# A change to a kernel

A Trainium2 kernel in raw Bass. Each change is traced through the code before it is run; then its result is given, and at the end why.

## The inputs

From the reference program:

~~~python
kernel_name = 'mk_flamingo_gated_d2_seqx_r4_b24d50'
~~~

The reference program's inputs, by name, type and shape:

~~~text
x: float32 [8, 112, 1024]
ctx_4096: float32 [8, 375, 1024]
g_xattn: float32 [2]
g_ffn: float32 [2]
L0_xattn_Wq: float32 [1024, 4096]
L0_xattn_Wk: float32 [1024, 1024]
L0_xattn_Wv: float32 [1024, 1024]
L0_xattn_Wo: float32 [4096, 1024]
L0_xattn_q_norm_w: float32 [128]
L0_xattn_k_norm_w: float32 [128]
L0_ffn_weight: float32 [1024, 1024]
L1_xattn_Wq: float32 [1536, 1024]
L1_xattn_Wk: float32 [384, 1024]
L1_xattn_Wv: float32 [384, 1024]
L1_xattn_Wo: float32 [1024, 1536]
L1_ffn_A: float32 [8, 16, 1024]
L1_ffn_B: float32 [8, 1024, 16]
L1_ffn_Wr: float32 [8, 1024]
L1_ffn_br: float32 [8]
~~~

## The kernel

This version passes the check below. Parts that the changes do not touch are left out, as marked.

~~~python
from collections import namedtuple
from contextlib import ExitStack
import math
import numpy as np
import concourse.bass as bass
from concourse import mybir
F32 = mybir.dt.float32
F32R = mybir.dt.float32r
ACT = mybir.ActivationFunctionType
ALU = mybir.AluOpType
AX = mybir.AxisListType
BATCH, QLEN, HID = 8, 112, 1024
CTX = 375
# ... lines 14 to 16 left out
P = 128
TT = TOKENS // P
KS = HID // P
CT = 3
CR = CTX // CT
# ... lines 22 to 24 left out
BANK = 512
# ... lines 26 to 35 left out
    for _ in program:
# ... lines 37 to 46 left out
def flamingo(nc, x, ctx4096, g_xattn, g_ffn, wq0, wk0, wv0, wo0, qw0, kw0, wffn0,
# ... lines 48 to 50 left out
    def sem(name):
        in_use.append(nc.alloc_semaphore(name=name))
# ... lines 53 to 61 left out
    def dram(name, shape, dt=F32):
        return nc.dram_tensor(name, shape, dt, kind="Internal").ap()
# ... lines 64 to 72 left out
    with stack:
        ident = sb(stack, "ident", [P, P])
# ... lines 75 to 80 left out
        def first_layer():
            D, CW = L0.d, L0.cw
            NX = (BATCH * CTX + P - 1) // P
            NT = NX + TT
            NP = (NT + 1) // 2
            NQ = L0.kvh
            NJ = 7
            HK = KS // 2
# ... lines 89 to 95 left out
            xin = at("p0_xin", [P, 2, HID], F32, X0 + 16384)
# ... lines 97 to 104 left out
            xf = [at("p0_xf0", [P, 2, KS, P], F32, R2 + 40960), at("p0_xf1", [P, 2, KS, P], F32, X0 + 16384)]
# ... lines 106 to 123 left out
            xb, tb = pb[5:7], pb[7]
            qy, qt = pb[5:7], [pb[7], pb[4]]
            c_loaded, c_made, gated = sem("c_loaded"), sem("c_made"), sem("gated")
            xin_loaded, xf_loaded, v_stored, q_stored = ([sem(f"p0_{n}{p}") for p in range(2)] for n in ("xl", "xfl", "vst", "qst"))
            raw_loaded, bg_loaded, bg_stored = ([sem(f"p0_{n}{r}") for r in range(4)] for n in ("rawl", "bgl", "bgs"))
            quad_loaded = [sem(f"p0_quad{r}") for r in range(4)]
            ws_loaded = [sem(f"p0_wsl{j}") for j in range(NJ)]
            bg_summed, padded, xt_stored, k_stored = sem("p0_bgsum"), sem("p0_pad"), sem("p0_xtst"), sem("p0_kst")
            w_sum_dve, w_sum_pool, w_hi, w_lo_dve, w_lo_pool = (sem(f"p0_{n}") for n in ("wsumd", "wsump", "whi", "wlod", "wlop"))
            x_turned, x_copied, x_summed, x_hi, x_lo, x_lo_pool = (sem(f"p0_{n}") for n in ("xturn", "xcopy", "xsum", "xhi", "xlo", "xlop"))
            y_done, c_set, c_add = (sem(f"p0_{n}") for n in ("ydone", "cset", "cadd"))
            squared, summed, rooted, inverted, normed = (sem(f"p0_{n}") for n in ("sq_s", "sum_s", "root_s", "inv_s", "norm_s"))
            k_turned, k_staged = sem("p0_kturn"), sem("p0_kstaged")
            l_stats, l_mv, l_sd, l_rstd, l_shift, l_done = (sem(f"p0_{n}") for n in ("lst", "lmv", "lsd", "lrstd", "lshift", "ldone"))
            xq_loaded = [sem(f"p0_xql{i}") for i in range(4)]
            xq_hi, xq_lo = sem("p0_xqhi"), sem("p0_xqlo")
            q_ready, q_normed, q_turned, q_staged = (sem(f"p0_{n}") for n in ("qready", "qnorm", "qturn", "qstaged"))
# ... lines 141 to 147 stand in the diff
            ALONE = {1: ((0, 0), (0, 1), ALU.add), 2: (0, 0), 3: (0, 0), 6: (0, 1)}
            W_SUM = {2: ((0, 0), (1, 1), ALU.add), 3: ((0, 1), (1, 1), ALU.subtract), 4: ((1, 0), (0, 0), ALU.subtract),
                     5: ((0, 0), (0, 1), ALU.add), 6: ((1, 0), (1, 1), ALU.add)}
            W_PLAIN = {0: (0, 0), 1: (1, 1)}
# ... lines 152 to 177 stand in the diff
                    for p in range(NP):
                        yield from pair(w, p)
            def pair(w, p):
                nw, np = (w, p + 1) if p + 1 < NP else (w + 1, 0)
                js = list(steps(p))
                slots = {j: [] for j in js}
                after = {j: js[min(m + 1, len(js) - 1)] for m, j in enumerate(js)}
                if nw < 2:
# ... lines 186 to 192 stand in the diff
                        slots[after[at_j]].append(("XL", nw, np, i))
# ... lines 194 to 200 stand in the diff
                            slots[j + 1].insert(0, ("M", p, c))
                        slots[6].append(("K", p, 1))
                        slots[6].append(("N", p, 0))
                    else:
                        slots[3].insert(0, ("N", p, 1))
# ... lines 206 to 241 stand in the diff
            assert all(y_at[e] == n for e, n in made.items())
            sum_at = {e[1:]: n for n, e in enumerate(e for e in order if e[0] == "XH" and summing(e[2], e[3]))}
            low_dve = {e[1:]: n for n, e in enumerate(e for e in order if e[0] == "XL" and e[3] not in (3, 4))}
            low_pool = {e[1:]: n for n, e in enumerate(e for e in order if e[0] == "XL" and e[3] in (3, 4))}
            turn_at = {e[1:]: n for n, e in enumerate(e for e in order if e[0] == "X")}
            norm_at = {e[1:]: n for n, e in enumerate(e for e in order if e[0] == "N")}
            key_at = {e[1:]: n for n, e in enumerate(e for e in order if e[0] == "K")}
            lat_at = {e[1]: n for n, e in enumerate(e for e in order if e[0] == "L")}
            set_by, add_by = {}, {}
            for e in order:
                if e[0] == "E":
                    w, p, j = e[1:]
# ... lines 254 to 263 stand in the diff
                if j in (3, 4):
                    eng.wait_ge(x_lo_pool, low_pool[w, p, j] + 1)
                else:
                    eng.wait_ge(x_lo, low_dve[w, p, j] + 1)
# ... lines 268 to 273 stand in the diff
                eng.wait_ge(quad_loaded[QUAD[b]], 16)
                for k in range(HK):
                    eng.tensor_tensor(wr[j][:, 1, k, :], quads[QUAD[a]][:, k, :], quads[QUAD[b]][:, k, :], op).then_inc(signal, 1)
            def low_x(eng, signal, w, p, j):
                n = made[w, p, j]
                eng.wait_ge(x_hi, n + 1)
                if summing(p, j):
                    src = xr[:, n % 10, 1, :, :]
                else:
                    t, h = x_of(p, j)
                    src = xf[0 if w == 0 else p % 2][:, t, HK * h:HK * h + HK, :]
                eng.tensor_tensor(xs[:, n % 10, 1, :, :], src, f32(xs[:, n % 10, 0, :, :]), ALU.subtract).then_inc(signal, 1)
            def previous(w, p, back):
                p -= back
                return (w, p) if p >= 0 else (w - 1, p + NP) if w else None
# ... lines 289 to 295 stand in the diff
                eng.wait_ge(w_lo_pool, m * HK // 2)
            def wait_slab(eng, s):
                if s % 2:
                    eng.wait_ge(w_lo_pool, N_WK // 2 + s // 2 + 1)
                else:
                    eng.wait_ge(w_lo_dve, N_WK + N_WK // 2 + s // 2 + 1)
            def slab(s):
                return raw[:, s // 2 % 4, s % 2, :]
# ... lines 304 to 314 stand in the diff
                t = i - NX
                return kl_d[c * G:(c + 1) * G, :, t * P:(t + 1) * P].rearrange("g d s -> d g s")
            def v_target(i, c):
                cols = slice(c * CW, (c + 1) * CW)
                if i < NX:
                    return v_d[i * P:i * P + rows(i), cols]
                return vl_d[(i - NX) * P:(i - NX + 1) * P, cols]
            def v_stored_by(p):
                return 16 * sum(4 if late(m) else 2 for m in range(p % 2, p + 1, 2))
            class Room:
                @staticmethod
                def stored(sp):
                    sp.wait_ge(k_stored, 16 * N_KEY)
                    sp.wait_ge(v_stored[0], v_stored_by(NP - 2))
                    sp.wait_ge(v_stored[1], v_stored_by(NP - 1))
# ... lines 330 to 339 left out
                def room(pool):
                    pool.wait_ge(q_ready, 1)
                    pool.wait_ge(k_stored, 16 * N_KEY)
# ... lines 343 to 365 left out
            with nc.Block() as block:
                @block.sync
                def _(sp):
                    def load_x(i):
                        if i >= 2:
                            sp.wait_ge(x_turned, tiles_by(i - 2))
                        if i == NX - 1:
                            sp.wait_ge(padded, 2)
                        src = ctx_rows[i * P:i * P + rows(i), :] if i < NX else x_rows[(i - NX) * P:(i - NX + 1) * P, :]
                        sp.dma_start(xin[0:rows(i), i % 2, :], src).then_inc(xin_loaded[i % 2], 16)
                    def load_xf(p):
                        if p >= 2:
                            wait_pair(sp, 1, p - 2)
                        else:
                            wait_pair(sp, 0, NP - 1)
# ... lines 381 to 387 stand in the diff
                            for j in (0, 1):
# ... lines 389 to 393 left out
                    def load_sum(m):
                        j, k = B_SUMS[m]
                        if m < 4:
                            sp.wait_ge(w_lo_dve, N_WK)
                        else:
                            sp.wait_ge(bg_stored[m % 4], 16 * (m // 4))
                        for o, (h, c) in enumerate(W_SUM[j][0:2]):
                            sp.dma_start(raw[:, m % 4, o, :], wv0[h * BANK + k * P:h * BANK + (k + 1) * P, c * CW:(c + 1) * CW]).then_inc(bg_loaded[m % 4], 16)
                    def store_sum(m):
                        j, k = B_SUMS[m]
# ... lines 404 to 413 stand in the diff
                    sp.dma_start(kw[:], kw0.rearrange("(n a) -> n a", a=1)).then_inc(c_loaded, 16)
                    sp.dma_start(brb[:], br1.rearrange("(a n) -> a n", a=1).broadcast_to([P, 8])).then_inc(c_loaded, 16)
# ... lines 416 to 429 stand in the diff
                            sp.wait_ge(k_staged, key_at[p, c] + 1)
# ... lines 431 to 439 left out
                        elif e[0] == "E" and e[1] == 1 and e[3] >= 3:
# ... lines 441 to 445 left out
                        if e[0] == "E" and e[1:] == (0, 12, 6):
                            for r in range(4):
                                sp.wait_ge(bg_stored[r], 16 * (len(B_SUMS) // 4))
# ... lines 449 to 455 stand in the diff
                        if e[0] == "XH" and e[1] == 1 and e[3] == steps(e[2])[0]:
# ... lines 457 to 460 left out
                            elif p + 1 < NP:
                                load_xf(p + 1)
# ... lines 463 to 474 stand in the diff
                        q, t = n // TT, T_ORDER[n % TT]
# ... lines 476 to 490 left out
                    for c, w in enumerate((wk1, wv1)):
                        sp.dma_start(w1_raw[:, c], w.rearrange("(m p) k -> p m k", p=P)).then_inc(w1_loaded[c], 16)
                    for i in range(3):
                        sp.dma_start(xc_raw[:, i, 1, :, :], xT_d[i]).then_inc(xc_loaded[i], 16)
                @block.gpsimd
                def _(pool):
                    pool.memset(ident[:], 0.0).then_inc(c_made, 1)
# ... lines 498 to 500 left out
                    pool.affine_select(out=ident[:], in_=ident[:], compare_op=ALU.not_equal, fill=1.0,
                                       base=0, pattern=[[-1, P]], channel_multiplier=1).then_inc(c_made, 1)
                    def cut(s):
                        w, k = slab_to(s)
# ... lines 505 to 511 stand in the diff
                        elif e[0] == "XH" and summing(*e[2:]):
# ... lines 513 to 515 left out
                            if w == 0:
                                pool.wait_ge(x_copied, max(turn_at[p, q] for q in range(4 if late(p) else 2)
                                                           if x_turn_tile(q, not late(p)) in (a, b)) + 1)
                            else:
# ... lines 520 to 525 stand in the diff
                        elif e[0] == "B":
                            m = e[1] - 2
# ... lines 528 to 531 left out
                        elif e[0] == "WV":
                            j, m = e[1], V_ORDER.index(e[1])
# ... lines 534 to 540 stand in the diff
                            pool.memset(xin[64:P, (NX - 1) % 2, :], 0.0).then_inc(padded, 1)
                            pool.wait_ge(padded, 2)
                        elif e[0] == "WQ" and e[1] % 2:
# ... lines 544 to 546 left out
                    finish(att.gpsimd(pool))
                @block.tensor
# ... lines 549 to 564 stand in the diff
                        wait_x(pe, w, p, j)
                        back = previous(w, p, 1)
                        alone = not late(p)
                        if back is not None:
# ... lines 569 to 574 left out
                            else:
                                last_j = ends[{5: 3, 6: 4}.get(j, j)]
                                src = (pw, pp, last_j) if (pw, pp, last_j) in add_by else (pw, pp, 3)
                                pe.wait_ge(c_add, add_by[src])
                        if not alone and j == 5:
                            pe.wait_ge(c_add, add_by[w, p, 3])
# ... lines 581 to 589 stand in the diff
                        last.then_inc(y_done, 1)
                    def turn_k(p, c):
# ... lines 592 to 596 left out
                        for g in range(G):
                            last = pe.transpose(tb[:, g * P:g * P + r], cb[0:r, p % 2, c, g * D:(g + 1) * D], ident[0:r, 0:r])
                        last.then_inc(k_turned, 1)
                    def q_product(n):
                        q, t = n // TT, T_ORDER[n % TT]
                        if q == 0:
                            pe.wait_ge(xq_lo, n + 1)
                        if n == 0:
                            pe.wait_ge(k_staged, N_KEY)
                            pe.wait_ge(c_add, N_ADD)
                            pe.wait_ge(x_copied, len(turn_at))
# ... lines 608 to 610 left out
                        for k in range(KS):
                            if n % TT == 0:
                                wait_slab(pe, q * KS + k)
                            last = product(pe, qy[n % 2][:], xq[:, t, 0, k, :], xq[:, t, 1, k, :],
                                           w[:, 0, k, :], w[:, 1, k, :], k == 0, k == KS - 1)
                        last.then_inc(q_ready, 1)
                    def turn_q(n):
# ... lines 618 to 620 left out
                        for g in range(G):
                            last = pe.transpose(qt[n % 2][:, g * P:(g + 1) * P], qn[:, n % 2, g * D:(g + 1) * D], ident[:])
                        last.then_inc(q_turned, 1)
# ... lines 624 to 632 left out
                    for n in range(NQ * TT):
# ... lines 634 to 636 left out
                        if n == 52:
                            for _ in range(G):
# ... lines 639 to 643 left out
                def _(act):
                    def copy_x(p, q):
                        t, h = x_turn_tile(q, not late(p))
                        n = turn_at[p, q]
                        act.wait_ge(x_turned, n + 1)
                        if p:
                            wait_pair(act, 0, p - 1)
                            act.wait_ge(xt_stored, 16 * p)
                        act.activation(xf[0][:, t, HK * h:HK * h + HK, :], xb[n % 2][:].rearrange("p (m s) -> p m s", m=HK), ACT.Copy).then_inc(x_copied, 1)
                    def high_x(w, p, j):
# ... lines 654 to 659 stand in the diff
                        else:
                            t, h = x_of(p, j)
                            if w == 0:
                                act.wait_ge(x_copied, max(turn_at[p, q] for q in range(4 if late(p) else 2) if x_turn_tile(q, not late(p)) == (t, h)) + 1)
                            else:
                                act.wait_ge(xf_loaded[p % 2], 16 * (p // 2) + 16)
                            src = xf[0 if w == 0 else p % 2][:, t, HK * h:HK * h + HK, :]
                        act.activation(xs[:, n % 10, 0, :, :], src, ACT.Copy).then_inc(x_hi, 1)
                    def take(w, p, j):
                        if j >= 2:
                            return
                        act.wait_ge(y_done, y_at[w, p, j] + 1)
                        past = previous(w, p, 2)
                        for c, s in (((2, 1.0), (3, -1.0)) if j == 0 else ((1, 1.0), (0, -1.0))):
                            if past is not None:
                                pw, pp = past
                                if pw == 0:
                                    if (pp, c) in key_at:
                                        act.wait_ge(k_turned, key_at[pp, c] + 1)
                                else:
                                    act.wait_ge(v_stored[pp % 2], v_stored_by(pp))
                            elif w == 0 and p == 1:
# ... lines 682 to 689 stand in the diff
                        r = rows(quarter(c, p)[0])
                        act.wait_ge(c_add, add_by[0, p, {1: 3, 2: 4, 3: 5, 0: 6}[c]])
# ... lines 692 to 699 left out
                    def put_k(p, c):
                        r, n = rows(quarter(c, p)[0]), key_at[p, c]
                        act.wait_ge(k_turned, n + 1)
# ... lines 703 to 717 left out
                    def cut_w(s):
                        w, k = slab_to(s)
                        act.wait_ge(raw_loaded[s // 2 % 4], 16 * (s // 8) + 16)
                        if k == 0:
                            q = s // KS
                            if q == 0:
                                act.wait_ge(y_done, y_at[1, NP - 1, 1] + 1)
                            elif q == 1:
                                act.wait_ge(y_done, N_Y)
                            else:
                                act.wait_ge(q_ready, TT * (q - 1))
                        act.activation(w[:, 0, k, :], slab(s), ACT.Copy).then_inc(w_hi, 1)
# ... lines 730 to 740 left out
                    def put_q(n):
                        p = n % 2
                        act.wait_ge(q_turned, n + 1)
# ... lines 744 to 750 stand in the diff
                            copy_x(*e[1:])
                        elif e[0] == "XH":
                            high_x(*e[1:])
                        elif e[0] == "WK":
# ... lines 755 to 769 stand in the diff
                            act.wait_ge(c_loaded, 80)
# ... lines 771 to 773 left out
                        elif e[0] == "E":
# ... lines 775 to 777 left out
                        elif e[0] == "M":
                            root(*e[1:])
                        elif e[0] == "K":
# ... lines 781 to 806 left out
                def _(dve):
                    def take(w, p, j):
                        if not adds(p, j):
                            return
                        dve.wait_ge(y_done, y_at[w, p, j] + 1)
# ... lines 812 to 817 left out
                    def total(p, c):
# ... lines 819 to 823 left out
                        dve.tensor_reduce(inv[0:r, n % 4, :], sq[0:r, :].rearrange("p (g d) -> p g d", g=G), AX.X, ALU.add).then_inc(summed, 1)
# ... lines 825 to 832 left out
                    def layer_norm(t):
# ... lines 834 to 837 left out
                        dve.wait_ge(xin_loaded[i % 2], 16 * (i // 2) + 16)
                        for h in range(2):
                            dve.bn_stats(stats[:, p, h, :], xin[:, i % 2, h * BANK:(h + 1) * BANK]).then_inc(l_stats, 1)
# ... lines 841 to 850 left out
                    def cut_w(s):
                        w, k = slab_to(s)
                        dve.wait_ge(w_hi, 2 * N_WK + s + 1)
                        dve.tensor_tensor(w[:, 1, k, :], slab(s), f32(w[:, 0, k, :]), ALU.subtract).then_inc(w_lo_dve, 1)
# ... lines 855 to 858 left out
                    def norm_q(n):
# ... lines 860 to 863 left out
                        dve.tensor_reduce(q_inv[:, p, :], q_sq[:].rearrange("p (g d) -> p g d", g=G), AX.X, ALU.add).then_inc(summed, 1)
# ... lines 865 to 871 left out
                                          q_inv[:, p, :].unsqueeze(2).broadcast_to([P, G, D]), ALU.mult).then_inc(q_normed, 1)
# ... lines 873 to 883 stand in the diff
                            j, m = e[1], V_ORDER.index(e[1])
                            for k in range(0, HK, 2):
                                dve.wait_ge(w_hi, N_WK + HK * m + k + 1)
                                dve.tensor_tensor(ws[j][:, 1, k, :], raw_of(j, k), f32(ws[j][:, 0, k, :]), ALU.subtract).then_inc(w_lo_dve, 1)
                        elif e == ("K", 0, 1):
                            dve.wait_ge(c_loaded, 80)
                            dve.tensor_scalar(qw[:], qw[:], L0.scale, None, ALU.mult).then_inc(gated, 1)
                        elif e[0] == "E":
# ... lines 892 to 894 left out
                        elif e[0] == "M":
# ... lines 896 to 918 left out
        def attend(n, L, wo, x_sb, place, banks, ready, source=None, tail_count=4):
            D, U, NB = L.d, L.units, BATCH
# ... lines 921 to 924 left out
            NG = L.kvh
            NK = G * D // P
            NS = 2 * NK
            PIECES = 2 * TT
            RAW = 2
# ... lines 930 to 965 left out
            w_hi = [place(f"whi{i}", [P, NK, BANK], F32R) for i in range(3)]
# ... lines 967 to 980 left out
            qk_loaded, v_loaded, r_loaded, r_stored = ([sem(f"{tag}_{w}{p}") for p in range(2)] for w in ("qkl", "vl", "rl", "rst"))
            raw_loaded = [sem(f"{tag}_rawl{r}") for r in range(RAW)]
            q_hi, k_hi, q_cut, k_cut, v_hi, v_cut = (sem(f"{tag}_{w}") for w in ("qhi", "khi", "qcut", "kcut", "vhi", "vcut"))
            scored, maxed, exped = (sem(f"{tag}_{w}") for w in ("scored", "maxed", "exped"))
            inverted, r_turned, r_copied = (sem(f"{tag}_{w}") for w in ("inverted", "rturned", "rcopied"))
# ... lines 986 to 1101 left out
            def tensor(pe):
# ... lines 1103 to 1111 left out
                def turn(u, x):
# ... lines 1113 to 1117 left out
                    for h in range(G):
                        last = pe.transpose(tb[x % 2][0:r, h * QLEN:(h + 1) * QLEN], pr[:, p, h, x * CR:x * CR + r], ident[0:QLEN, 0:QLEN])
# ... lines 1120 to 1134 left out
                def project_piece(q, bank):
# ... lines 1136 to 1139 left out
                    for k in range(NK):
                        last = product(pe, bank[:], oh[g % 2][:, k, t * P:(t + 1) * P], ol[g % 2][:, k, t * P:(t + 1) * P],
# ... lines 1142 to 1158 left out
                def turn_slab(u):
                    if flip and u % NB in SLAB_AT:
# ... lines 1161 to 1167 left out
                        for m in range(G):
                            last = pe.transpose(y[:, m * P:(m + 1) * P], raw[:, w % RAW, m * P:(m + 1) * P], ident[:])
# ... lines 1170 to 1203 left out
                first = PIECES * (NG - 1)
# ... lines 1205 to 1280 left out
            def vector(dve):
# ... lines 1282 to 1360 left out
                first = PIECES * (NG - 1)
# ... lines 1362 to 1366 left out
        def second_layer():
            L, D, CW = L1, L1.d, L1.cw
            NX = (BATCH * CTX + P - 1) // P
# ... lines 1370 to 1403 left out
            NW = EX + ER
# ... lines 1405 to 1425 left out
            w_turned, w_hi, w_lo = (sem(f"mid_{n}") for n in ("wturn", "whi", "wlo"))
# ... lines 1427 to 1537 left out
            order = list(events())
# ... lines 1539 to 1577 left out
            NG = NF + 3
# ... lines 1579 to 1583 left out
            xb, ub, db = at_banks[3:5], at_banks[5:7], at_banks[1:3]
# ... lines 1585 to 1600 left out
            with nc.Block() as block:
                @block.sync
                def _(sp):
# ... lines 1604 to 1659 left out
                def _(pool):
# ... lines 1661 to 1667 left out
                def _(pe):
                    def turn_w(s):
# ... lines 1670 to 1674 left out
                        for m in range(FS):
                            last = pe.transpose(tb[s % 2][:, m * P:(m + 1) * P], w1_raw[:, c, m, k * P:(k + 1) * P], ident[:])
                        last.then_inc(w_turned, 1)
                    def keys(i):
# ... lines 1679 to 1682 left out
                        for k in range(KS):
                            if i == 0:
                                pe.wait_ge(w_lo, k + 1)
                            last = product(pe, kb[0:r, 0:CW], xc[:, p, 0, k, 0:r], xc[:, p, 1, k, 0:r],
                                           w1[:, 0, 0, k, :], w1[:, 0, 1, k, :], k == 0, k == KS - 1)
                        last.then_inc(k_done, 1)
                    def values(i):
# ... lines 1690 to 1695 left out
                        for k in range(KS):
                            if i == 0:
                                pe.wait_ge(w_lo, KS + k + 1)
                            last = product(pe, vb[0:r, 0:CW], x_hi[:, k, 0:r], x_lo[:, k, 0:r],
                                           w1[:, 1, 0, k, :], w1[:, 1, 1, k, :], k == 0, k == KS - 1)
                        last.then_inc(v_done, 1)
                    def turn_keys(i):
# ... lines 1703 to 1706 left out
                        for m in range(G):
                            last = pe.transpose(bb[0:D, m * P:m * P + r], yn[0:r, i % 2, m * D:(m + 1) * D], ident[0:r, 0:r])
                        last.then_inc(b_done, 1)
                    def turn_x(n):
# ... lines 1711 to 1714 left out
                        for q in range(2):
                            if n:
                                pe.wait_ge(t_lo, 2 * n - 1 + q)
                            for m in range(G):
                                k = G * q + m
                                last = pe.transpose(tb[q][:, m * P:(m + 1) * P], xn[:, n % 2, k * P:(k + 1) * P], ident[:])
                            last.then_inc(t_done, 1)
                    def forward(t, h):
# ... lines 1723 to 1729 left out
                        for k in range(KS):
                            last = product(pe, fb[h][:], xt[:, t % 2, 0, k, :], xt[:, t % 2, 1, k, :],
                                           wf_hi[:, k, cols], wf_lo[:, k, cols], k == 0, k == KS - 1)
                        last.then_inc(f_done, 1)
                    def turn_q(f):
                        pe.wait_ge(q_loaded[f % 2], 16 * (f // 2) + (16 * EX if f == NG - 1 else 16))
                        for q in range(2):
# ... lines 1737 to 1741 left out
                            for m in range(G):
                                k = G * q + m
                                last = pe.transpose(tb[q][:, m * P:m * P + r], rows_q[0:r, f % 2, k * P:(k + 1) * P], ident[0:r, 0:r])
                            last.then_inc(q_turned, 1)
                    def columns(f, g):
# ... lines 1747 to 1759 left out
                        for k in range(KS):
                            last = product(pe, ob[n % 4][:, 0:width(g)].rearrange("p (t n) -> p t n", n=P), s_hi[:, k, :], s_lo[:, k, :],
# ... lines 1762 to 1784 left out
                    for e in tail():
# ... lines 1786 to 1789 left out
                        elif e[0] == "T":
                            pe.wait_ge(n_done, t + 1)
                            for q in range(2):
                                if t:
                                    pe.wait_ge(x_lo, 2 * t - 1 + q)
                                for m in range(G):
                                    k = G * q + m
                                    last = pe.transpose(xb[q][:, m * P:(m + 1) * P], ln_x[:, p, k * P:(k + 1) * P], ident[:])
                                last.then_inc(x_turned, 1)
                        elif e[0] == "U":
# ... lines 1800 to 1804 left out
                            for k in range(KS):
                                last = product(pe, ub[p][:, 0:NW], lx[:, p, 0, k, :], lx[:, p, 1, k, :], wra[:, 0, k, :], wra[:, 1, k, :], k == 0, k == KS - 1)
# ... lines 1807 to 2080 left out
        xT_d = dram("xT0_d", ((BATCH * CTX + P - 1) // P + TT, P, KS, P))
# ... lines 2082 to 2091 left out
def kernel(**inputs):
# ... lines 2093 to 2098 left out
    for name in _INS:
        a = _np.ascontiguousarray(inputs[name])
        arrays[f"in_{name}_dram"] = a
        args.append(nc.dram_tensor(f"in_{name}_dram", a.shape, _mybir.dt.from_np(a.dtype), kind="ExternalInput").ap())
    args.append(nc.dram_tensor("out_0_dram", (BATCH, QLEN, HID), _mybir.dt.float32, kind="ExternalOutput").ap())
# ... lines 2104 to 2106 left out
~~~

## The check

Each version is built for the chip and then run in the instruction-level simulator with its race detector on. The run must end, and the outputs must be finite and agree with the reference within bounds. A version can fail by a data race, a semaphore race, a deadlock, NaN or inf, wrong values, a read of memory that it has not written, or a refusal by the build. The simulator fills memory that was never written with NaN and refuses most reads of bytes that still belong to an earlier tile.

## Change 1, to the kernel above

~~~diff
--- before.py
+++ after.py
@@ -141,7 +141,13 @@
             def rows(i):
                 return BATCH * CTX - (NX - 1) * P if i == NX - 1 else P
             def steps(p):
-                return range(NJ) if 2 * p + 1 < NT else (1, 2, 3, 6)
+                return range(NJ) if p else (1, 2, 3, 6)
+            def first(p):
+                return 2 * p - 1 if p else 0
+            def tile_of(p, t):
+                return first(p) + t
+            def pair_of(i):
+                return (i + 1) // 2
             X_SUM = {0: ((1, 0), (1, 1), ALU.add), 1: ((0, 0), (0, 1), ALU.add), 2: ((0, 0), (1, 1), ALU.add),
                      5: ((1, 0), (0, 0), ALU.subtract), 6: ((0, 1), (1, 1), ALU.subtract)}
             X_PLAIN = {3: (0, 0), 4: (1, 1)}
@@ -152,26 +158,27 @@
             QUAD = {(0, 0): 0, (1, 1): 1, (0, 1): 2, (1, 0): 3}
             ADDS = {2: (0, 3), 3: (1, 3), 4: (2, 0), 5: (3,), 6: (0,)}
             def x_of(p, j):
-                if 2 * p + 1 < NT:
+                if p:
                     return X_SUM.get(j) or X_PLAIN[j]
                 return ALONE[j]
             def summing(p, j):
                 return len(x_of(p, j)) == 3
             def adds(p, j):
-                return [c for c in ADDS.get(j, ()) if 2 * p + 1 < NT or c < 2]
+                return [c for c in ADDS.get(j, ()) if p or c < 2]
             def sets(p, j):
                 return [c for c, s in ((2, 1.0), (3, -1.0))] if j == 0 else [1, 0]
             def late(p):
-                return 2 * p + 1 < NT
+                return p > 0
             def events():
-                for j in range(NJ):
-                    if 2 <= j + 1 < NJ:
-                        yield ("WS", j + 1)
+                yield ("X", 0, 0)
+                yield ("X", 0, 1)
+                for m in range(4):
+                    j = W_ORDER[m]
+                    yield ("WS", W_ORDER[m + 1])
+                    if m == 3:
+                        yield ("WS", W_ORDER[5])
                     for k in range(HK):
                         yield ("WK", j, k)
-                    if j == 0:
-                        for q in range(4):
-                            yield ("X", 0, q)
                     yield ("XH", 0, 0, j)
                     yield ("XL", 0, 0, j)
                 for w in range(2):
@@ -186,7 +193,9 @@
                     for m, i in enumerate(steps(np)):
                         at_j = (0, 1, 2, 3, 4, 5, 6)[m]
                         if len(js) < NJ:
-                            at_j = js[min(m // 2, 3)]
+                            at_j = js[(m + 1) // 2]
+                        elif np == 0:
+                            at_j = (3, 4, 5, 6)[m]
                         elif w == 0 and nw == 0:
                             at_j = (1, 2, 3, 3, 4, 4, 5)[m] + (2 * np >= NX)
                         slots[at_j].append(("XH", nw, np, i))
@@ -194,7 +203,7 @@
                 if w == 0:
                     if nw == 0:
                         for q in range(4 if late(np) else 2):
-                            slots[q // 2 + (2 * np >= NX)].insert(q % 2, ("X", np, q))
+                            slots[js[q // 2 + (2 * np >= NX)]].insert(q % 2, ("X", np, q))
                     if late(p):
                         for j, c in ((3, 1), (4, 2), (5, 3)):
                             slots[j].insert(0, ("N", p, c))
@@ -206,36 +215,41 @@
                         slots[6].insert(0, ("M", p, 1))
                         slots[6].append(("N", p, 0))
                     if p:
-                        slots[js[0]] = [("M", p - 1, 0), ("K", p - 1, 2)] + slots[js[0]]
-                        slots[js[1]] = [("K", p - 1, 3)] + slots[js[1]]
-                        slots[js[2]] = [("K", p - 1, 0)] + slots[js[2]]
+                        slots[0] = [("M", p - 1, 0)] + ([("K", p - 1, 2)] if late(p - 1) else []) + slots[0]
+                        slots[1] = ([("K", p - 1, 3)] if late(p - 1) else []) + slots[1]
+                        slots[2] = [("K", p - 1, 0)] + slots[2]
+                    else:
+                        for m, j in enumerate((0, 4, 5)):
+                            slots[js[m]] = [("WK", j, k) for k in range(HK)] + slots[js[m]]
+                        slots[2] = [("WS", W_ORDER[6])] + slots[2]
                     if late(p):
-                        for j, i in ((4, 2 * p + 5), (5, 2 * p + 4)):
+                        for j, i in ((4, 2 * p + 4), (5, 2 * p + 3)):
                             if NX <= i < NT:
                                 slots[j].append(("L", i - NX))
                                 slots[j + 1].append(("LA", i - NX))
                         if 1 <= p <= 11:
                             slots[2].append(("B", 2 * (p - 1)))
                             slots[4].append(("B", 2 * (p - 1) + 1))
-                    if p == NP - 2:
-                        for j in (0, 4, 5):
-                            slots[j].append(("WV", j))
                     if p == NP - 1:
-                        for j in js:
-                            slots[j].append(("WV", j))
-                        slots[6].append(("M", p, 0))
-                        slots[6].append(("K", p, 1))
-                        slots[6].append(("K", p, 0))
+                        for m, j in enumerate(V_ORDER[:5]):
+                            slots[m + 2].append(("WV", j))
                 else:
-                    if p == NP - 2:
-                        slots[4] += [("XQ", 4), ("XQ", 5)]
+                    if p == 0:
+                        slots[1] = [("WV", V_ORDER[5])] + [("M", NP - 1, 0), ("K", NP - 1, 2)] + slots[1]
+                        slots[2] = [("WV", V_ORDER[6])] + [("K", NP - 1, 3)] + slots[2]
+                        slots[3] = [("K", NP - 1, 0)] + slots[3]
                     if p == NP - 1:
-                        slots[1] += [("WQ", k) for k in range(4)]
-                        slots[2] += [("WQ", k) for k in range(4, KS)] + [("XQ", 0)]
+                        slots[2] += [("WQ", k) for k in range(4)]
+                        slots[3] += [("WQ", k) for k in range(4, KS)]
+                        for t in range(3):
+                            slots[4 + t].append(("XQ", t))
                 for j in js:
                     yield ("Y", w, p, j)
                     yield ("E", w, p, j)
                     yield from slots[j]
+            W_ORDER = (1, 2, 3, 6, 0, 4, 5)
+            W_DVE, W_POOL = (2, 5), (3, 6, 4)
+            V_ORDER = (1, 2, 3, 0, 4, 6, 5)
             order = list(events())
             y_at = {e[1:]: n for n, e in enumerate(e for e in order if e[0] == "Y")}
             made = {e[1:]: n for n, e in enumerate(e for e in order if e[0] == "XH")}
@@ -254,10 +268,11 @@
                     set_by[w, p, j] = max(set_by.values(), default=0) + (2 if j < 2 else 0)
                     add_by[w, p, j] = max(add_by.values(), default=0) + len(adds(p, j))
             N_Y, N_SET, N_ADD, N_KEY = len(y_at), max(set_by.values()), max(add_by.values()), len(key_at)
-            V_ORDER = [e[1] for e in order if e[0] == "WV"]
+            assert [e[1] for e in order if e[0] == "WK"] == [j for j in W_ORDER for _ in range(HK)]
+            assert [e[1] for e in order if e[0] == "WV"] == list(V_ORDER)
             N_WK = NJ * HK
             B_SUMS = [(j, k) for j in sorted(W_SUM) for k in range(HK)]
-            T_ORDER = (4, 5, 0, 1, 2, 3, 6)
+            T_ORDER = range(TT)
             def raw_of(j, k):
                 return raw[:, 2 * j + k // 2, k % 2, :] if j < 2 else wr[j][:, 1, k, :]
             def wait_x(eng, w, p, j):
@@ -268,6 +283,10 @@
             def wait_pair(eng, w, p):
                 for j in steps(p)[-1], 4 if late(p) else 3:
                     wait_x(eng, w, p, j)
+            def wait_w22(eng):
+                eng.wait_ge(w_sum_pool, 2 * HK)
+                eng.wait_ge(w_sum_dve, HK)
+                eng.wait_ge(w_lo_dve, HK)
             def sum_w(eng, signal, j):
                 a, b, op = W_SUM[j]
                 eng.wait_ge(quad_loaded[QUAD[a]], 16)
@@ -289,7 +308,7 @@
             def x_turn_tile(q, alone):
                 return (0, q) if alone else ((1, 0), (1, 1), (0, 0), (0, 1))[q]
             def tiles_by(i):
-                return turn_at[i // 2, 1 if i % 2 or i == NT - 1 else 3] + 1
+                return turn_at[pair_of(i), 3 if i % 2 else 1] + 1
             def wait_slab_v(eng, j):
                 m = V_ORDER.index(j) + 1
                 eng.wait_ge(w_lo_dve, N_WK + m * HK // 2)
@@ -304,11 +323,11 @@
             def slab_to(s):
                 return wb[0 if s // KS % 2 == 0 else 3], s % KS
             def xq_group(t):
-                return {4: 0, 5: 0, 0: 1, 1: 1, 2: 2, 3: 2, 6: 3}[t]
+                return t // 2
             def q_stored_by(p, n):
                 return sum(1 for m in range(n) if m % 2 == p)
             def quarter(c, p):
-                return 2 * p + c // 2, c % 2
+                return tile_of(p, c // 2), c % 2
             def k_target(i, c):
                 if i < NX:
                     return kT_d[c * CW:(c + 1) * CW, i * P:i * P + rows(i)].rearrange("(g d) s -> d g s", g=G)
@@ -381,7 +400,7 @@
                             sp.wait_ge(x_turned, len(turn_at))
                             sp.wait_ge(xt_stored, 16 * NP)
                         n = 2 if late(p) else 1
-                        sp.dma_start(xf[p % 2][:, 0:n, :, :], xT_d[2 * p:2 * p + n].rearrange("t p k n -> p t k n")).then_inc(xf_loaded[p % 2], 16)
+                        sp.dma_start(xf[p % 2][:, 0:n, :, :], xT_d[first(p):first(p) + n].rearrange("t p k n -> p t k n")).then_inc(xf_loaded[p % 2], 16)
                     def load_w(m):
                         c, r = m // 4, 2 * (m % 4)
                         if m < 4:
@@ -404,10 +423,10 @@
                         sp.wait_ge(bg_summed, m + 1)
                         sp.dma_start(wsum_d[j, k], raw[:, m % 4, 0, :]).then_inc(bg_stored[m % 4], 16)
                     def load_xq(n):
-                        for t in ((4, 5), (0, 1), (2, 3), (6,))[n]:
+                        for t in ((0, 1), (2, 3), (4, 5), (6,))[n]:
                             sp.dma_start(xq_raw[:, t, 1, :, :], xT_d[NX + t]).then_inc(xq_loaded[n], 16)
+                    load_x(0)
                     load_x(1)
-                    load_x(0)
                     sp.dma_start(gates[:, 0:2], g_xattn.rearrange("(a n) -> a n", a=1).broadcast_to([P, 2])).then_inc(c_loaded, 16)
                     sp.dma_start(gates[:, 2:4], g_ffn.rearrange("(a n) -> a n", a=1).broadcast_to([P, 2])).then_inc(c_loaded, 16)
                     sp.dma_start(qw[:], qw0.rearrange("(n a) -> n a", a=1)).then_inc(c_loaded, 16)
@@ -416,14 +435,14 @@
                     for e in order:
                         if e[0] == "X":
                             p, q = e[1:]
-                            if q == 1 and late(p) and 2 * p + 3 < NT:
-                                load_x(2 * p + 3)
-                            elif q == 3 and 2 * p + 2 < NT:
+                            if q == 1 and 2 * p + 2 < NT:
                                 load_x(2 * p + 2)
+                            elif q == 3 and 2 * p + 1 < NT:
+                                load_x(2 * p + 1)
                             if q == (3 if late(p) else 1):
                                 n = 2 if late(p) else 1
                                 sp.wait_ge(x_copied, turn_at[p, q] + 1)
-                                sp.dma_start(xT_d[2 * p:2 * p + n].rearrange("t p k n -> p t k n"), xf[0][:, 0:n, :, :]).then_inc(xt_stored, 16)
+                                sp.dma_start(xT_d[first(p):first(p) + n].rearrange("t p k n -> p t k n"), xf[0][:, 0:n, :, :]).then_inc(xt_stored, 16)
                         elif e[0] == "K":
                             p, c = e[1:]
                             i, h = quarter(c, p)
@@ -449,7 +468,7 @@
                             for j in (0, 1):
                                 h, c = W_PLAIN[j]
                                 sp.dma_start(raw[:, 2 * j:2 * j + 2].rearrange("p a b n -> p (a b) n"), block_of(wv0, h, c)).then_inc(ws_loaded[j], 16)
-                        if e[0] == "E" and e[1] == 0 and ((e[2] == NP - 2 and e[3] in (4, 5)) or (e[2] == NP - 1 and e[3] in (2, 3, 6))):
+                        if e[0] == "E" and e[1:3] == (0, NP - 1) and e[3] >= 2:
                             w, p, j = e[1:]
                             sp.wait_ge(y_done, y_at[w, p, j] + 1)
                             sp.dma_start(wr[j][:, 1, :, :], wsum_d[j].rearrange("k p n -> p k n")).then_inc(ws_loaded[j], 16)
@@ -463,12 +482,9 @@
                         if e[0] == "E" and e[1:] == (1, 1, 6):
                             for m in range(4):
                                 load_w(m)
-                        if e[0] == "E" and e[1:] == (1, NP - 2, 4):
-                            sp.wait_ge(y_done, y_at[1, NP - 2, 4] + 1)
-                            load_xq(0)
-                        if e[0] == "E" and e[1] == 1 and e[2] == NP - 1 and e[3] in (2, 3):
+                        if e[0] == "E" and e[1:3] == (1, NP - 1) and e[3] in (2, 3, 4):
                             sp.wait_ge(y_done, y_at[e[1:]] + 1)
-                            load_xq(e[3] - 1)
+                            load_xq(e[3] - 2)
                     sp.wait_ge(v_stored[0], v_stored_by(NP - 2))
                     load_xq(3)
                     def store_q(n):
@@ -505,7 +521,7 @@
                         pool.wait_ge(w_hi, 2 * N_WK + s + 1)
                         pool.tensor_tensor(w[:, 1, k, :], slab(s), f32(w[:, 0, k, :]), ALU.subtract).then_inc(w_lo_pool, 1)
                     for e in order:
-                        if e[0] == "WS" and e[1] in (2, 4, 6):
+                        if e[0] == "WS" and e[1] in W_POOL:
                             sum_w(pool, w_sum_pool, e[1])
                         elif e[0] == "XL" and e[3] in (3, 4):
                             low_x(pool, x_lo_pool, *e[1:])
@@ -520,6 +536,8 @@
                                 pool.wait_ge(xf_loaded[p % 2], 16 * (p // 2) + 16)
                             if n >= 10:
                                 pool.wait_ge(y_done, n - 9)
+                            elif n >= 8:
+                                wait_w22(pool)
                             src = xf[0 if w == 0 else p % 2]
                             pool.tensor_tensor(xr[:, n % 10, 1, :, :], src[:, a[0], HK * a[1]:HK * a[1] + HK, :],
                                                src[:, b[0], HK * b[1]:HK * b[1] + HK, :], op).then_inc(x_summed, 1)
@@ -534,7 +552,7 @@
                             for k in range(1, HK, 2):
                                 pool.wait_ge(w_hi, N_WK + HK * m + k + 1)
                                 pool.tensor_tensor(ws[j][:, 1, k, :], raw_of(j, k), f32(ws[j][:, 0, k, :]), ALU.subtract).then_inc(w_lo_pool, 1)
-                        elif e == ("X", NX // 2 - 2, 1):
+                        elif e == ("X", pair_of(NX - 3), 3):
                             pool.wait_ge(x_turned, tiles_by(NX - 3))
                             pool.memset(xin[32:64, (NX - 1) % 2, :], 0.0).then_inc(padded, 1)
                             pool.wait_ge(padded, 1)
@@ -549,16 +567,16 @@
                 def _(pe):
                     def turn_x(p, q):
                         t, h = x_turn_tile(q, not late(p))
-                        i, n = 2 * p + t, turn_at[p, q]
+                        i, n = tile_of(p, t), turn_at[p, q]
                         if i < NX:
-                            pe.wait_ge(xin_loaded[t], 16 * p + 16)
+                            pe.wait_ge(xin_loaded[i % 2], 16 * (i // 2) + 16)
                         else:
                             pe.wait_ge(l_done, lat_at[i - NX] + 1)
                         if n >= 2:
                             pe.wait_ge(x_copied, n - 1)
                         for m in range(HK):
                             k = HK * h + m
-                            last = pe.transpose(xb[n % 2][:, m * P:(m + 1) * P], xin[:, t, k * P:(k + 1) * P], ident[:])
+                            last = pe.transpose(xb[n % 2][:, m * P:(m + 1) * P], xin[:, i % 2, k * P:(k + 1) * P], ident[:])
                         last.then_inc(x_turned, 1)
                     def multiply(w, p, j):
                         n = y_at[w, p, j]
@@ -581,9 +599,10 @@
                         if not alone and j == 6:
                             pe.wait_ge(c_add, add_by[w, p, 4])
                         for k in range(HK):
-                            if w == 0 and p == 0:
-                                pe.wait_ge(w_lo_dve, HK * j + k + 1)
-                            elif w == 1 and p == 0 and k == 0:
+                            fresh = p == 0 or (p == 1 and j in (0, 4, 5))
+                            if w == 0 and fresh:
+                                pe.wait_ge(w_lo_dve, HK * W_ORDER.index(j) + k + 1)
+                            elif w == 1 and fresh and k == 0:
                                 wait_slab_v(pe, j)
                             last = product(pe, yb[j][:], xs[:, n % 10, 0, k, :], xs[:, n % 10, 1, k, :],
                                            ws[j][:, 0, k, :], ws[j][:, 1, k, :], k == 0, k == HK - 1)
@@ -654,6 +673,8 @@
                         n = made[w, p, j]
                         if n >= 10:
                             act.wait_ge(y_done, n - 9)
+                        elif n >= 8:
+                            wait_w22(act)
                         if summing(p, j):
                             act.wait_ge(x_summed, sum_at[w, p, j] + 1)
                             src = xr[:, n % 10, 1, :, :]
@@ -682,8 +703,6 @@
                                 act.wait_ge(w_sum_pool, 3 * HK)
                                 act.wait_ge(w_sum_dve, 2 * HK)
                                 act.wait_ge(w_lo_dve, N_WK)
-                            if w == 1 and p < 2:
-                                act.wait_ge(k_turned, N_KEY)
                             act.activation(cb[:, p % 2, c, :], yb[j][:], ACT.Copy, scale=s).then_inc(c_set, 1)
                     def square(p, c):
                         n = norm_at[p, c]
@@ -744,7 +763,7 @@
                         if n >= 2:
                             act.wait_ge(q_stored[p], 16 * (n // 2))
                         act.activation(q_stage[:, p, :, :], qt[p][:].rearrange("p (g s) -> p g s", g=G), ACT.Copy, scale=qw[:]).then_inc(q_staged, 1)
-                    for r, (h, c) in enumerate(((0, 0), (1, 1), (0, 1), (1, 0))):
+                    for r, (h, c) in ((1, (1, 1)), (0, (0, 0)), (2, (0, 1)), (3, (1, 0))):
                         act.dma_start(quads[r], block_of(wk0, h, c)).then_inc(quad_loaded[r], 16)
                     for e in order:
                         if e[0] == "X":
@@ -755,15 +774,15 @@
                             j, k = e[1:]
                             if j < 2:
                                 act.wait_ge(quad_loaded[j], 16)
-                            elif j in (2, 4, 6):
-                                act.wait_ge(w_sum_pool, HK * ((2, 4, 6).index(j)) + k + 1)
+                            elif j in W_POOL:
+                                act.wait_ge(w_sum_pool, HK * W_POOL.index(j) + k + 1)
                             else:
-                                act.wait_ge(w_sum_dve, HK * ((3, 5).index(j)) + k + 1)
+                                act.wait_ge(w_sum_dve, HK * W_DVE.index(j) + k + 1)
                             act.activation(ws[j][:, 0, k, :], quads[j][:, k, :] if j < 2 else wr[j][:, 1, k, :], ACT.Copy).then_inc(w_hi, 1)
                         elif e[0] == "WV":
                             j = e[1]
                             act.wait_ge(ws_loaded[j], 16)
-                            act.wait_ge(y_done, y_at[0, NP - 2 if j in (0, 4, 5) else NP - 1, j] + 1)
+                            act.wait_ge(y_done, y_at[0, NP - 1, j] + 1)
                             for k in range(HK):
                                 act.activation(ws[j][:, 0, k, :], raw_of(j, k), ACT.Copy).then_inc(w_hi, 1)
                         elif e == ("K", 0, 1):
@@ -873,11 +892,11 @@
                     for e in order:
                         if e[0] == "XL" and e[3] not in (3, 4):
                             low_x(dve, x_lo, *e[1:])
-                        elif e[0] == "WS" and e[1] in (3, 5):
+                        elif e[0] == "WS" and e[1] in W_DVE:
                             sum_w(dve, w_sum_dve, e[1])
                         elif e[0] == "WK":
                             j, k = e[1:]
-                            dve.wait_ge(w_hi, HK * j + k + 1)
+                            dve.wait_ge(w_hi, HK * W_ORDER.index(j) + k + 1)
                             dve.tensor_tensor(ws[j][:, 1, k, :], quads[j][:, k, :] if j < 2 else wr[j][:, 1, k, :],
                                               f32(ws[j][:, 0, k, :]), ALU.subtract).then_inc(w_lo_dve, 1)
                         elif e[0] == "WV":
~~~

### Trace

1. The diff, hunk by hunk.
   - `steps`, `first`, `tile_of`, `pair_of`: pair 0 becomes the lone tile, and pairs 1 to 15 hold tiles 2p-1 and 2p.
   - `x_of`, `adds`, `late`: the same test. The prologue events take the order 1, 2, 3, 6.
   - `pair`: new slots for XH, X, K, M, WK, WS, L, WV and XQ. The blocks at `NP - 2` are removed, and those at `NP - 1` get new bodies.
   - `W_ORDER`, `W_DVE`, `W_POOL`, `V_ORDER`: fixed orders, with two asserts and `T_ORDER = range(TT)`.
   - `wait_w22`: guards `xs`/`xr` slots 8 and 9.
   - `tiles_by`, `quarter`, `xq_group`, `load_xf`, `load_xq`: index maps.
   - SP: order of the `xin` loads, the `xT_d` stores and the `wr` loads.
   - Pool: sum list and padding trigger. PE: `xin` slot and fresh-weight waits.
   - ACT: a `k_turned` wait dropped, quad load order, weight counters. DVE: weight counters.

2. Sizes. BATCH*CTX = 3000, so NX = 24, with 56 rows in tile 23. TT = 7, NT = 31, NP = 16, HK = 4. Pair 0 is tile 0, pair 1 is tiles 1 and 2, pair 12 is tiles 23 and 24, and pair 15 is tiles 29 and 30. All 31 tiles are covered once.

3. Do the `xin` loads keep slot and count in step? SP issues 0, 1, then 2 at X(0,1), 4 at X(1,1), 3 at X(1,3), and at the end 30 at X(14,1) and 29 at X(14,3). Even tiles go to slot 0 in order and odd tiles to slot 1, so `16 * (i // 2) + 16` is right. `load_x(3)` waits for `tiles_by(1)` = turn (1,3), which is tile 1, half 1, by `x_turn_tile`. Padding: `("X", pair_of(21), 3)` is (11,3). Tile 21 leaves slot 1 there, and `load_x(23)` waits for `padded` 2. This closes.

4. Does the layer norm reach every query tile? p = 10 gives tile 24, p = 11 gives 26 and 25, p = 12 gives 28 and 27, p = 13 gives 30 and 29. Tile 25 is loaded after X(12,3), in slot 2 of pair 11; its L is in slot 5. X(12,0), which turns tile 24, comes after L(0) of pair 10. No cycle.

5. Weights in the first pass. WK runs 1, 2, 3, 6 in the prologue; pair 0, with js = (1, 2, 3, 6), adds WK 0 in slot 1, WK 4 in slot 2 and WK 5 in slot 3. WS 2, 3, 6 and 4 come in the prologue and WS 5 in slot 2. `("WS", 0)` is in neither list, so it does nothing. Pool sums 3, 6, 4 match `W_POOL`, and DVE sums 2, 5 match `W_DVE`. PE waits `HK * W_ORDER.index(j) + k + 1` for pair 0 and for j in (0, 4, 5) of pair 1. Closed, and the assert on WK order holds.

6. Slots 8 and 9. Pair 0 takes n = 0..3, pair 1 takes 4..10; n = 8 is in slot 3. `wait_w22` asks for 8 on the Pool sum counter (sums 3 and 6), 4 on the DVE one (sum 2) and 4 on `w_lo_dve` (WK 1). These are all the users of quad (1,1). n = 10 waits for `y_done` 1. The addresses are left out, but the waits can be met.

7. Second-pass weights. Slots 2 to 6 of pair 15 take WV 1, 2, 3, 0, 4; pair (1,0) takes WV 6 in slot 1 and WV 5 in slot 2. That is `V_ORDER`. Y(1,0,6) follows WV 6, and Y(1,1,5) follows WV 5. The `wr[j]` loads wait for `y_done` of (0,15,j), the last use. Closed.

8. The dropped `k_turned` wait. At (1,0) `previous` by 2 is (0,14), and at (1,1) it is (0,15); both wait per column on `key_at`. K(15,2), K(15,3) and K(15,0) are emitted in pair (1,0), and K(15,1) in slot 6 of pair 15. Covered.

9. Are all key events of the lone pair emitted? `late(0)` is false, so the branch with `slots[6].append(("K", p, 1))` is not taken. The else branch holds N(0,1) in slot 3, M(0,1) and N(0,0) in slot 6. Formerly the lone pair got M(p,0), K(p,1) and K(p,0) from the old body of the `NP - 1` block. Now pair 1 adds M(0,0), nothing for c = 2 and c = 3 since `late(p - 1)` is false, and `slots[2] = [("K", p - 1, 0)]`. The whole of `events` and `pair` is printed between hunks and kernel, and no line yields ("K", 0, 1).

10. What goes with that event?
    - The key quarter (0,1) is normalised but never turned or stored, so 128 columns of `kT_d` stay unwritten in rows 512 to 1023. `N_KEY` = `len(key_at)` shrinks too, and `(pp, c) in key_at` skips it; no count catches the loss.
    - ACT: `elif e == ("K", 0, 1):` then `act.wait_ge(c_loaded, 80)` never runs.
    - DVE: the same event held `dve.wait_ge(c_loaded, 80)` and `dve.tensor_scalar(qw[:], qw[:], L0.scale, ...).then_inc(gated, 1)`. Both vanish, so `qw` stays unscaled and `gated` misses this increment.

11. Which consequence is met first? `kw` is loaded by DMA with `.then_inc(c_loaded, 16)`. K(0,1) used to be the first K event, so ACT passed `c_loaded` 80 there before any other `put_k`. Now the first is K(0,0) in pair 1. The body of `put_k` is left out. `put_q` is printed with `scale=qw[:]`, and `kw` has the same form, so a read of `kw` there is probable. Its printed wait is on `k_turned`, which PE raises, and no printed PE wait involves `c_loaded`. The Trainium skill states for DMA that only the full completion count shows that data has landed. Elapsed time therefore orders nothing between that load and the ACT read, and it is left open whether another line orders them.

12. Later, `put_q` reads `qw` on ACT. If an unseen line waits there for the full `gated` count, ACT stops for ever. After that, attention would read the unwritten columns of `kT_d` as NaN. Both come after pair 1 of the first pass.

13. Forecast. The lost ("K", 0, 1) is certain on every schedule, and no path leaves the output right. Ranked by time: first the unordered read of a DMA-loaded constant (`kw`) at the first remaining `put_k`; then a hang on `gated`; then unwritten key columns. A data race is the likeliest first report, with a hang close behind, because the `put_k` body and the `gated` waits are not visible.

Verdict before the run: it fails with a data race (chance of passing: 3 in 100).

### Result

The version produced NaN or inf.

~~~text
NonfiniteError: kT0_d has 16384 nan elements, 34.13333333333333%
~~~

## Trying a fix

Steps 9 and 10 found it: ("K", 0, 1) is never yielded. The 16384 NaN elements are 128 * 128, tile 0's columns in a read of 128 by 375. The lone pair's branch must yield that event after ("M", 0, 1), as the late branch does.

~~~diff
--- before.py
+++ after.py
@@ -214,4 +214,5 @@
                         slots[3].insert(0, ("N", p, 1))
                         slots[6].insert(0, ("M", p, 1))
+                        slots[6].append(("K", p, 1))
                         slots[6].append(("N", p, 0))
                     if p:
~~~

Every engine walks the same order, so the event restores the turn, the store, the wait for c_loaded and the scaling of qw, and N_KEY rises by one. M(0,1) stands earlier in the slot and N(0,0) later, as in late pairs. The risk is a fault that the missing columns hid, in the query products or the xq loads, or a left-out wait that assumes the old key order. A pass is likely. Chance of passing: 85 in 100.

The patched version passed the check.

The pass confirms that the missing event was the fault, and the patch cures it, giving up no part of the change; the patched version was not run on a chip. The forecast's "as in late pairs" is right for N(p,0) only: a late pair has M(p,1) in slot 4, not in slot 6. That the event restores the turn and the store rests partly on left-out bodies. Pair 0 is the only lone pair, so no other place needs mending.

## Why change 1 failed

The rule comes from the code: every key quarter of a tile, context or query, needs its own `K` event, because the turn, the copy and the store all follow the event list. Before the change the `p == NP - 1` block supplied that event for the lone pair. The waits gave no protection, since `N_KEY` is `len(key_at)`.

A chip would be harmed as well (not run): those keys would be whatever DRAM held.

The trace in hindsight. Steps 9 and 10 found the missing event and the unwritten columns, and step 12 named the NaN. Step 13 then ranked an unordered read of `kw` first.

Step 11 could only guess that `put_k` reads `kw`, and it left open whether an unseen line orders that read: "has the same form, so a read of `kw` there is probable". The printed lines prove that the `c_loaded` waits tied to the event disappear on ACT and DVE, not that an access races. They do prove that the quarter loses its event, that `N_KEY` hides the loss, and that the simulator leaves NaN in memory never written. Step 13 ranked by time, yet the two consequences that it put ahead rest on lines left out, so NaN belonged first.

Step 12 said that ACT "stops for ever" on `gated`, but only under an unseen wait. The first run reports neither a race nor a hang before the NaN. The patched version has the event again, so the lost waits and the lost scaling are back too.

To carry over. When a change moves the odd-sized group in an event schedule, list every event kind for that group and compare with the full set, because counts derived from the same list shrink with a missing event. Rank the consequence that printed lines prove above one that needs an unseen access.
